# A change to a kernel

A Trainium2 kernel in Tile for eight cores. Each change is traced through the code before it is run; then its result is given, and at the end why.

## The inputs

From the reference program:

~~~python
kernel_name = 'mk_seq_postln_d1_jaxref_r4_3dbb13'
~~~

The reference program's inputs, by name, type and shape, before any split over the cores:

~~~text
L0_attn_u: bfloat16 [2, 2048, 256]
L0_attn_in_proj_w: bfloat16 [256, 1288]
L0_attn_conv_weight: bfloat16 [768, 1, 4]
L0_attn_conv_bias: bfloat16 [768]
L0_attn_dt_bias: bfloat16 [8]
L0_attn_A_log: bfloat16 [8]
L0_attn_D_param: bfloat16 [8]
L0_attn_norm_weight: bfloat16 [512]
L0_attn_out_proj_w: bfloat16 [512, 256]
L0_ffn_Wr: bfloat16 [256, 8]
L0_ffn_W1: bfloat16 [8, 256, 1024]
L0_ffn_b1: bfloat16 [8, 1024]
L0_ffn_W2: bfloat16 [8, 1024, 256]
L0_ffn_b2: bfloat16 [8, 256]
~~~

## The kernel

This version passes the check below. Parts that the changes do not touch are left out, as marked.

~~~python
import concourse.bass as bass
from concourse import mybir
from concourse.libnrt import PhysicalAddress, get_dma_mask_from_physical, logical_to_physical_core_id
from concourse.kernels.custom_comms.operand import DstId, remote_transfer
BF = mybir.dt.bfloat16
F32 = mybir.dt.float32
I16 = mybir.dt.int16
ACT = mybir.ActivationFunctionType
ALU = mybir.AluOpType
AX = mybir.AxisListType
NT = 4
H = 8
E = 8
CAP = 64
LIMIT = 64
NP = 4
EPS = 1e-5
def input_shard_spec():
    return {"L0_attn_u": ("core_a", ("core_b", "hbm"), None)}
def route(arm, dst_rank):
    base = arm.logical - arm.logical % 8
    pd = logical_to_physical_core_id(base + dst_rank, arm.node_id_4, trn_type="TRN2")
    pa = PhysicalAddress.from_phys(pd)
    return DstId(rid=pa.rid, pnc=pa.pnc), get_dma_mask_from_physical(arm.pa.phys, pd)
def pick(mask, taken, n):
    eng = [e for e in range(16) if (mask & ~taken) >> e & 1][:n]
    assert len(eng) == n
    return sum(1 << e for e in eng)
def kernel(tc, ins, outs):
# ... lines 30 to 34 left out
    V, S, G, T = nc.vector, nc.scalar, nc.gpsimd, nc.tensor
    def after(later, earlier, sync=False):
        cls = mybir.DependencyClass.Sync if sync else mybir.DependencyClass.NoSync
        tc.add_manual_dep(later.ins, earlier.ins.name, mybir.DependencyInfo(cls, mybir.DependencyReason.DATA), reason="order")
    from contextlib import ExitStack
    with ExitStack() as top:
        sb = top.enter_context(tc.sbuf_pool(name="sb", bufs=1))
        ps = top.enter_context(tc.psum_pool(name="ps", bufs=4))
        def pa(shape, dt, name):
            return ps.tile(shape, dt, name=name, tag="a", bufs=2)
        def ph_(shape, dt, name):
            return ps.tile(shape, dt, name=name, tag="h", bufs=2)
        def py_(shape, dt, name):
            return ps.tile(shape, dt, name=name, tag="y", bufs=2)
        def pc_(i, shape, dt, name):
            return ps.tile(shape, dt, name=name, tag=f"c{i}", bufs=1)
        turn = [0]
        def pn(shape, dt, name):
            i = turn[0] % 6
            turn[0] += 1
            return (ph_, py_, lambda *x: pc_(0, *x), ph_, py_, lambda *x: pc_(1, *x))[i](shape, dt, name)
        inbox = sb.tile([128, 3, 512], BF, name="inbox")
        tin = sb.tile([128, 2, 4], F32, name="tin")
        halo = sb.tile([3, 256], BF, name="halo")
        every = sb.tile([128, 8, 1024], BF, name="every")
        cc = top.enter_context(tc.collective(replica_groups=[list(range(8))],
                                             shared_outs=[inbox[:], tin[:], halo[:], every[:]], sems=6))
        ut = sb.tile([128, NT, 256], BF, name="ut")
        nc.sync.dma_start(out=ut[:], in_=u.rearrange("b (t p) d -> p (b t) d", p=128))
        w_in = sb.tile([128, 2, 1288], BF, name="w_in", tag="w_in")
        winr = win.rearrange("(k p) c -> p k c", p=128)
        nc.scalar.dma_start(out=w_in[:, :, 512:1288], in_=winr[:, :, 512:1288])
        dtb = sb.tile([128, H], BF, name="dtb")
        nc.sync.dma_start(out=dtb[:], in_=ins["L0_attn_dt_bias"][:].partition_broadcast(128))
        alog = sb.tile([128, H], BF, name="alog")
        nc.sync.dma_start(out=alog[:], in_=ins["L0_attn_A_log"][:].partition_broadcast(128))
        cw = sb.tile([128, 6, 4], BF, name="cw")
        nc.sync.dma_start(out=cw[:], in_=ins["L0_attn_conv_weight"].rearrange("(c p) o k -> p c (o k)", p=128))
        cb_bf = sb.tile([128, 6], BF, name="cb_bf")
        nc.sync.dma_start(out=cb_bf[:], in_=ins["L0_attn_conv_bias"].rearrange("(c p) -> p c", p=128),)
        wr = sb.tile([128, 2, E + 1], BF, name="wr")
# ... lines 76 to 78 left out
        dcol = sb.tile([128, 4], BF, name="dcol")
# ... lines 80 to 82 left out
        w_out = sb.tile([128, 4, 256], BF, name="w_out")
        nc.sync.dma_start(out=w_out[:], in_=wout.rearrange("(c p) d -> p c d", p=128))
        nw = sb.tile([128, 4], BF, name="nw")
        nc.sync.dma_start(out=nw[:], in_=ins["L0_attn_norm_weight"].rearrange("(c p) -> p c", p=128))
        b1r = sb.tile([64, 128], BF, name="b1r")
        nc.sync.dma_start(out=b1r[:], in_=ins["L0_ffn_b1"].rearrange("e (ft f) -> (e ft) f", f=128))
        b2 = sb.tile([E, 256], BF, name="b2")
        nc.sync.dma_start(out=b2[:], in_=ins["L0_ffn_b2"][:, :])
        w1 = sb.tile([128, E, 2, 1024], BF, name="w1")
        w2 = sb.tile([128, E, 8, 256], BF, name="w2")
        def load_w(i, behind=None):
            e = i // 2
            if i % 2 == 0:
                d = nc.sync.dma_start(out=w1[:, e], in_=W1d[e].rearrange("(k p) f -> p k f", p=128))
            else:
                d = nc.sync.dma_start(out=w2[:, e], in_=W2d[e].rearrange("(ft p) d -> p ft d", p=128))
            if behind is not None:
                after(d, behind, sync=True)
        for i in range(4):
            load_w(i)
        ones = sb.tile([128, 512], BF, name="ones")
        V.memset(ones[:], 1.0)
        zer = sb.tile([128, 512], BF, name="zer")
        V.memset(zer[:], 0.0)
        ident = sb.tile([128, 128], BF, name="ident")
        G.affine_select(out=ident[:], in_=ones[:, 0:128], pattern=[[-1, 128]], compare_op=ALU.is_equal, fill=0.0, base=0, channel_multiplier=1)
        le = sb.tile([128, 128], BF, name="le")
        G.affine_select(out=le[:], in_=ones[:, 0:128], pattern=[[1, 128]], compare_op=ALU.is_ge, fill=0.0, base=0, channel_multiplier=-1)
        gt = sb.tile([128, 128], BF, name="gt")
        G.affine_select(out=gt[:], in_=ones[:, 0:128], pattern=[[-1, 128]], compare_op=ALU.is_gt, fill=0.0, base=0, channel_multiplier=1)
        S.preload_act_table_set("natural_log_exp_and_others")
        pw = pa([128, 512], F32, "pw")
        for i in range(9):
            T.matmul(pw[:], lhsT=ones[:, 0:128], rhs=ones[:], start=True, stop=True)
        for arm in tc.SwitchCoreId([mybir.EngineType.Pool], n=512):
            r = arm.logical % 8
            q = r % 4
            dst, mask = route(arm, r - q + (q + 1) % 4)
            cc.remote_dma_fused([remote_transfer(dst_ids=[dst], dma_engine_mask=pick(mask, 0, 1), remote_sem=cc.sems[0].sem,
                                                 src=ut[125:128, NT - 1, :] if q < 3 else zer[0:3, 0:256], dst=halo[:])])
        cc.wait_inc(cc.sems[0], 1, acquire=[halo[:]])
        dgs = sb.tile([128, 3072], BF, name="dgs", tag="dgs")[:].rearrange("p (c i j) -> p c i j", c=6, i=4)
# ... lines 125 to 127 left out
        uT = sb.tile([128, 2, 515], BF, name="uT")
        for k in range(2):
            p = pa([128, 512], BF, "puT")
            for t in range(NT):
                T.transpose(p[:, t * 128:(t + 1) * 128], ut[:, t, k * 128:(k + 1) * 128], ident[:])
            if k == 0:
                V.tensor_copy(uT[:, k, 3:515], p[:])
            else:
                S.copy(uT[:, k, 3:515], p[:])
        xpre = sb.tile([128, 6, 515], BF, name="xpre", tag="xpre")
        xs = sb.tile([128, 6, 512], BF, name="xs")
        order = [4, 5, 0, 1, 2, 3]
        pdt = pa([128, NT, H], F32, "pdt")
        for t in range(NT):
            for k in range(2):
                T.matmul(pdt[:, t, :], lhsT=uT[:, k, 3 + t * 128:3 + (t + 1) * 128], rhs=w_in[:, k, 1280:1288], start=(k == 0), stop=(k == 1))
        sm = lambda nm: sb.tile([128, NT, H], F32, name=nm)
# ... lines 145 to 147 left out
        aexp = sb.tile([128, H], F32, name="aexp")
# ... lines 149 to 160 left out
        dAb = sb.tile([128, 2, NT, H], BF, name="dAb")
# ... lines 162 to 164 left out
        for i, ct in enumerate(order):
# ... lines 166 to 168 left out
            if i % 3 == 2:
                V.tensor_copy(xpre[:, ct, 3:515], p[:])
            else:
                S.copy(xpre[:, ct, 3:515], p[:])
        won = sb.tile([128, 4, 272], BF, name="won")
        woT = sb.tile([128, 2, 512], BF, name="woT", tag="woT")
        for k in range(2):
            p = pn([128, 512], BF, "pwo")
            for ct in range(4):
                T.transpose(p[:, ct * 128:(ct + 1) * 128], w_out[:, ct, k * 128:(k + 1) * 128], ident[:])
            S.copy(woT[:, k, :], p[:])
        ph = pa([128, 2, 4], BF, "ph")
        for k in range(2):
            T.transpose(ph[:, k, 0:3], halo[:, k * 128:(k + 1) * 128], ident[0:3, 0:3])
        V.tensor_copy(uT[:, :, 0:3], ph[:, :, 0:3])
        p3 = pa([128, 6, 4], F32, "p3")
        for ct2 in range(6):
            for k in range(2):
                p3_i = T.matmul(p3[:, ct2, 0:3], lhsT=w_in[:, k, 512 + ct2 * 128:512 + (ct2 + 1) * 128], rhs=uT[:, k, 0:3], start=(k == 0), stop=(k == 1))
        V.tensor_copy(xpre[:, :, 0:3], p3[:, :, 0:3])
        prv = pa([128, 3, NT, H], F32, "prv")
        for j, lhs in enumerate((ones[:, 0:128], gt[:], le[:])):
            for hl in range(2):
                a = T.matmul(prv[:, j].rearrange("p t h -> p (t h)"), lhsT=lhs, rhs=dAb[:, hl].rearrange("p t h -> p (t h)"), start=(hl == 0), stop=(hl == 1))
                after(a, p3_i)
        tt = sb.tile([128, 9, 4], F32, name="tt")
# ... lines 195 to 198 left out
        tmsg = sb.tile([128, 4], F32, name="tmsg")
# ... lines 200 to 202 left out
        nwf = sb.tile([128, 4], F32, name="nwf")
        late = V.tensor_copy(nwf[:], nw[:])
        after(late, dA_i)
        pww = pa([128, 5, E + 1], F32, "pww")
        for ct in range(4):
            for k in range(2):
# ... lines 209 to 211 left out
        ww9 = sb.tile([128, 5, E + 1], F32, name="ww9")
        S.copy(ww9[:], pww[:])
        pu = pa([128, NT, E + 1], F32, "pu")
        for t in range(NT):
            for k in range(2):
                T.matmul(pu[:, t, :], lhsT=uT[:, k, 3 + t * 128:3 + (t + 1) * 128], rhs=wr[:, k, :], start=(k == 0), stop=(k == 1))
        u9 = sb.tile([128, NT, E + 1], F32, name="u9")
        S.copy(u9[:], pu[:])
        ww = sb.tile([128, 4, E], F32, name="ww")
        uwr = sb.tile([128, NT, E], F32, name="uwr")
        swr = sb.tile([128, E], F32, name="swr")
        def router_weights(behind):
            a = G.tensor_scalar(out=swr[:], in0=ww9[:, 4, 0:E], scalar1=-1.0 / 256, scalar2=None, op0=ALU.mult)
            after(a, behind)
            sw4 = swr[:].unsqueeze(1).to_broadcast([128, 4, E])
            G.tensor_tensor(out=ww[:], in0=ww9[:, 0:4, E:E + 1].to_broadcast([128, 4, E]), in1=sw4, op=ALU.mult)
            G.tensor_tensor(out=ww[:], in0=ww[:], in1=ww9[:, 0:4, 0:E], op=ALU.add)
            G.tensor_tensor(out=ww[:], in0=ww[:], in1=nwf[:].unsqueeze(2).to_broadcast([128, 4, E]), op=ALU.mult)
            G.tensor_copy(won[:, :, 256:264], ww[:])
            G.tensor_tensor(out=won[:, :, 264:272], in0=ww[:], in1=won[:, :, 256:264], op=ALU.subtract)
            G.tensor_tensor(out=uwr[:], in0=u9[:, :, E:E + 1].to_broadcast([128, NT, E]), in1=sw4, op=ALU.mult)
            G.tensor_tensor(out=uwr[:], in0=uwr[:], in1=u9[:, :, 0:E], op=ALU.add)
        b1T = sb.tile([128, 64], F32, name="b1T")
        pb1 = pa([128, 64], BF, "pb1")
        T.transpose(pb1[:], b1r[:], ident[0:64, 0:64])
        S.copy(b1T[:], pb1[:])
        mhalf = sb.tile([128, 4], F32, name="mhalf")
        V.memset(mhalf[:], -0.5)
        rank = sb.tile([128, E], F32, name="rank")
        G.iota(rank[:], pattern=[[-1, E]], base=E, channel_multiplier=0, allow_small_or_imprecise_dtypes=True)
        lt = sb.tile([128, 128], BF, name="lt")
        G.affine_select(out=lt[:], in_=ones[:, 0:128], pattern=[[1, 128]], compare_op=ALU.is_gt, fill=0.0, base=0, channel_multiplier=-1)
        iot = sb.tile([128, 512], I16, name="iot")
        G.iota(iot[:], pattern=[[1, 512]], base=0, channel_multiplier=0)
        sbase = sb.tile([128, E], BF, name="sbase")
# ... lines 247 to 250 left out
        for ct in order:
            pcv[ct] = p = pn([128, 512], F32, "pcv")
            for i in range(4):
                T.matmul(p[:], lhsT=dgs[:, ct, i, :], rhs=xpre[:, ct, i:i + 512], start=(i == 0), stop=(i == 3))
        for arm in tc.SwitchCoreId([mybir.EngineType.Pool], n=512):
            r = arm.logical % 8
            q = r % 4
            trs, taken = [], 0
            for k in range(2):
# ... lines 260 to 262 left out
                trs.append(remote_transfer(dst_ids=[dst], dma_engine_mask=m, remote_sem=cc.sems[4].sem,
                                           src=tmsg[:] if q + k + 1 < 4 else zer[:, 0:8].bitcast(F32), dst=tin[:, k, :]))
            cc.remote_dma_fused(trs)
        cc.wait_inc(cc.sems[4], 2, acquire=[tin[:]])
        rev, ecs, wst = (sm(n) for n in ("rev", "ecs", "wst"))
        tde = sb.tile([128, 9, 4], F32, name="tde")
# ... lines 269 to 273 left out
        cb = sb.tile([128, 6], F32, name="cb")
# ... lines 275 to 277 left out
        for c in range(NT):
            Al = sb.tile([128, H, 128], BF, name="Al", tag=f"Al{c}")
# ... lines 280 to 284 left out
        econ = sb.tile([128, 16], F32, name="econ")
        V.memset(econ[:], 2.718281828459045)
        tix = sb.tile([128, 2, 4], F32, name="tix")
# ... lines 288 to 291 left out
        tie = sb.tile([128, 2, 4], F32, name="tie")
        G.tensor_tensor(out=tie[:].rearrange("p k c -> p (k c)"), in0=econ[:, 0:8], in1=tix[:].rearrange("p k c -> p (k c)"), op=ALU.pow)
        din = sb.tile([128, 8, 128], BF, name="din")
        G.affine_select(out=din[:], in_=tie[:].rearrange("p k c -> p (k c)").unsqueeze(2).to_broadcast([128, 8, 128]), pattern=[[0, 8], [-1, 128]],
                        compare_op=ALU.is_equal, fill=0.0, base=0, channel_multiplier=1)
        ddk = sb.tile([128, 6, 4, 128], BF, name="ddk", tag="ddk")
        for j in range(6):
            for ct in range(4):
                V.tensor_scalar(out=ddk[:, j, ct, :], in0=ident[:], scalar1=tde[:, j + 1, ct:ct + 1], scalar2=None, op0=ALU.mult)
        xt = sb.tile([128, NT, 512], BF, name="xt", tag="xt")
        xdt = sb.tile([128, NT, 512], BF, name="xdt")
        xw = sb.tile([128, NT, 512], BF, name="xw", tag="xw")
        Bt = sb.tile([128, NT, 128], BF, name="Bt")
        SlT = sb.tile([128, 3, 4, 128], BF, name="SlT", tag="SlT")
        Sbf = sb.tile([128, NT, 512], BF, name="Sbf", tag="Sbf")
        msg = sb.tile([128, 4, 128], BF, name="msg")
        gz = sb.tile([128, NT, 512], BF, name="gz")
        with tc.manual_schedule(engines={mybir.EngineType.PE, mybir.EngineType.Activation, mybir.EngineType.DVE}):
            for ct in order:
                a = S.activation(out=xs[:, ct, :], in_=pcv[ct][:], func=ACT.Silu, bias=cb[:, ct:ct + 1])
                after(a, last_exp)
            pb = pa([128, NT, 128], BF, "pb")
            for c in range(NT):
                T.transpose(pb[:, c, :], xs[:, 4, c * 128:(c + 1) * 128], ident[:])
            V.tensor_copy(Bt[:], pb[:])
            pg = pa([128, NT, 128], F32, "pg")
            for c in range(NT):
                T.matmul(pg[:, c, :], lhsT=xs[:, 4, c * 128:(c + 1) * 128], rhs=xs[:, 5, c * 128:(c + 1) * 128], start=True, stop=True)
            Gm = sb.tile([128, NT, 128], BF, name="Gm")
            V.tensor_tensor(out=Gm[:], in0=pg[:], in1=le[:].unsqueeze(1).to_broadcast([128, NT, 128]), op=ALU.mult)
            last_xw = [None]
            def tokx(c):
                p = pn([128, H, 64], BF, "pxT")
                for ct in range(4):
                    T.transpose(p[:, 2 * ct:2 * ct + 2, :].rearrange("p h q -> p (h q)"), xs[:, ct, c * 128:(c + 1) * 128], ident[:])
                S.copy(xt[:, c], p[:].rearrange("p h q -> p (h q)"))
                last_xw[0] = V.tensor_tensor(out=xw[:, c].rearrange("p (h q) -> p h q", h=H), in0=xt[:, c].rearrange("p (h q) -> p h q", h=H), in1=wst[:, c].unsqueeze(2).to_broadcast([128, H, 64]), op=ALU.mult)
            def local(c):
                p = pn([128, 4, 128], F32, "pslT")
                for ct in range(4):
                    T.matmul(p[:, ct, :], lhsT=xw[:, c, ct * 128:(ct + 1) * 128], rhs=Bt[:, c, :], start=True, stop=True)
                S.copy(SlT[:, c], p[:])
            def zmul(c):
                p = pn([128, 512], F32, "pz")
                for k in range(2):
                    T.matmul(p[:], lhsT=uT[:, k, 3 + c * 128:3 + (c + 1) * 128], rhs=w_in[:, k, 0:512], start=(k == 0), stop=(k == 1))
                return p
# ... lines 339 to 344 left out
            local(1)
            pe = pa([128, 4, 128], F32, "pend")
            pel = {0: 5, 1: 4, 2: 2}
            fin = lambda c: [T.matmul(pe[:, ct, :], lhsT=ddk[:, pel[c], ct, :], rhs=SlT[:, c, ct, :], start=(c == 0 and ct == 0), stop=False, skip_group_check=True) for ct in range(4)]
            fin(0)
            local(2)
# ... lines 351 to 353 left out
            for ct in range(4):
                T.matmul(pe[:, ct, :], lhsT=xw[:, 3, ct * 128:(ct + 1) * 128], rhs=Bt[:, 3, :], start=False, stop=True, skip_group_check=True)
            S.copy(msg[:], pe[:])
            for c in range(1, NT):
                p = zmul(c)
                last_silu = S.activation(out=gz[:, c, :], in_=p[:], func=ACT.Silu)
            pSs = {}
            def home(c, behind=None):
                p = pSs[c] = pc_(c % 2, [128, 4, 128], F32, "pS")
                for ct in range(4 if c else 0):
                    a = T.matmul(p[:, ct, :], lhsT=Bt[:, c - 1, :], rhs=xw[:, c - 1, ct * 128:(ct + 1) * 128], start=(ct == 0), stop=False, skip_group_check=True)
                    if behind is not None and ct == 0:
                        after(a, behind)
                    for c2 in range(c - 1):
                        j = {(0, 2): 0, (1, 3): 1, (0, 3): 3}[(c2, c)]
                        T.matmul(p[:, ct, :], lhsT=SlT[:, c2, ct, :], rhs=ddk[:, j, ct, :], start=False, stop=False, skip_group_check=True)
            home(0)
            home(1)
        ecx = sb.tile([128, 3, 3, 4], F32, name="ecx")
        dn12 = sb.tile([128, 3072], BF, name="dn12", tag="dgs")[:].rearrange("p (i q n) -> p i q n", i=2, q=12)
        dn = [dn12[:, 0], dn12[:, 1], sb.tile([128, 12, 128], BF, name="dn3")]
# ... lines 375 to 377 left out
        for i in range(2):
            for k in range(3):
                for ct in range(4):
                    a = V.tensor_scalar(out=dn[i][:, 4 * k + ct, :], in0=ident[:], scalar1=ecx[:, i, k, ct:ct + 1], scalar2=None, op0=ALU.mult)
                    after(a, last_xw[0])
        last_dn = G.affine_select(out=dn[2][:, :, :], in_=ecx[:, 2].rearrange("p k c -> p (k c)").unsqueeze(2).to_broadcast([128, 12, 128]), pattern=[[0, 12], [-1, 128]],
# ... lines 384 to 387 left out
        ddg = sb.tile([128, 4, 128], BF, name="ddg")
        G.affine_select(out=ddg[:], in_=dcol[:].unsqueeze(2).to_broadcast([128, 4, 128]), pattern=[[0, 4], [-1, 128]],
                        compare_op=ALU.is_equal, fill=0.0, base=0, channel_multiplier=1)
        y0 = sb.tile([128, NT, 512], BF, name="y0", tag="y0")
        hb = lambda ap: ap.unsqueeze(2).to_broadcast([128, H, 64])
        h8 = lambda ap: ap.rearrange("p (h q) -> p h q", h=H)
        last_L = [None]
        Ls, Ms, Ys, yos = {}, {}, {}, {}
        def decay(c):
            L = Ls[c] = sb.tile([128, H, 128], BF, name="L", tag=f"L{c}")
            for g in range(2):
                p = ph_([128, 4, 128], F32, "pseg")
                for h4 in range(4):
                    T.matmul(p[:, h4, :], lhsT=Als[c][:, g * 4 + h4, :], rhs=le[:], start=True, stop=True)
                a = S.activation(out=L[:, g * 4:(g + 1) * 4, :], in_=p[:], func=ACT.Exp)
                after(a, last_silu)
                last_L[0] = a
        def masked(c, eng):
            M = Ms[c] = sb.tile([128, H, 128], BF, name="M", tag=f"M{c}")
            eng.tensor_tensor(out=M[:], in0=Ls[c][:], in1=Gm[:, c].unsqueeze(1).to_broadcast([128, H, 128]), op=ALU.mult)
        def xdts(c):
            return G.tensor_tensor(out=h8(xdt[:, c]), in0=h8(xt[:, c]), in1=hb(dt[:, c]), op=ALU.mult)
        def within(c, behind=None):
            cs = slice(c * 128, (c + 1) * 128)
            y = Ys[c] = py_([128, 512], F32, "Y")
            for ct in range(4):
                T.matmul(y[:, ct * 128:(ct + 1) * 128], lhsT=xs[:, ct, cs], rhs=ddg[:, ct, :], start=(ct == 0), stop=False, skip_group_check=True)
            for h in range(H):
                a = T.matmul(y[:, h * 64:(h + 1) * 64], lhsT=Ms[c][:, h, :], rhs=xdt[:, c, h * 64:(h + 1) * 64], start=False, stop=False, skip_group_check=True)
                if h == 0 and behind is not None:
                    after(a, behind)
        def arrive(c):
            p = pSs[c]
            for ct in range(4):
                for k in range(3):
                    d = dn[c - 1][:, 4 * k + ct, :] if c else (din[:, (k - 1) * 4 + ct, :] if k else ident[:])
                    T.matmul(p[:, ct, :], lhsT=inbox[:, k, ct * 128:(ct + 1) * 128], rhs=d, start=(c == 0 and ct == 0 and k == 0), stop=(k == 2), skip_group_check=True)
        def keep(c, copy):
            copy(Sbf[:, c], pSs[c][:].rearrange("p c n -> p (c n)"))
        def before(c):
            yos[c] = (pa if c < 2 else ph_)([128, 512], F32, "yo")
            T.matmul(yos[c][:], lhsT=xs[:, 5, c * 128:(c + 1) * 128], rhs=Sbf[:, c], start=True, stop=True)
        def scaled_before(c):
            V.tensor_tensor(out=h8(y0[:, c]), in0=h8(yos[c][:]), in1=hb(ecs[:, c]), op=ALU.mult)
        def gated(c):
            T.matmul(Ys[c][:], lhsT=ident[:], rhs=y0[:, c], start=False, stop=True, skip_group_check=True)
            V.tensor_tensor(out=yg[:, c, 0:512], in0=Ys[c][:], in1=gz[:, c], op=ALU.mult)
        xdts(0)
        xdts(1)
        for arm in tc.SwitchCoreId([mybir.EngineType.Pool], n=512):
            r = arm.logical % 8
            q = r % 4
            trs, taken = [], 0
            for k in range(3):
                dst, mask = route(arm, r - q + (q + k + 1) % 4)
                m = pick(mask, taken, 5)
                taken |= m
                trs.append(remote_transfer(dst_ids=[dst], dma_engine_mask=m, remote_sem=cc.sems[1].sem,
                                           src=msg[:].rearrange("p c n -> p (c n)") if q + k + 1 < 4 else zer[:], dst=inbox[:, k, :]))
            cc.remote_dma_fused(trs)
        cc.wait_inc(cc.sems[1], 15, acquire=[inbox[:]])
        xdts(2)
        last_xdt = xdts(3)
        mark = sb.tile([128, 8], BF, name="mark")
        got = G.tensor_copy(mark[:], inbox[:, 0, 0:8])
# ... lines 453 to 455 left out
        yg = sb.tile([128, 6, 515], BF, name="yg", tag="xpre")
        def idle(n):
            p = pa([128, 512], F32, "pw")
            for i in range(n):
                T.matmul(p[:], lhsT=ones[:, 0:128], rhs=ones[:], start=True, stop=True)
        with tc.manual_schedule(engines={mybir.EngineType.PE, mybir.EngineType.Activation, mybir.EngineType.DVE}):
            decay(0)
            idle(6)
            decay(1)
            arrive(0)
            masked(0, V)
            keep(0, V.tensor_copy)
            arrive(1)
            keep(1, S.copy)
            within(0)
            decay(2)
            before(0)
            masked(1, V)
            before(1)
            within(1)
            scaled_before(0)
            scaled_before(1)
            gated(0)
            decay(3)
            gated(1)
        masked(2, G)
        ygT = sb.tile([128, 2, 1288], BF, name="ygT", tag="w_in")[:].rearrange("p a b -> p (a b)")[:, 0:2048].rearrange("p (t c n) -> p t c n", t=NT, c=4)
        x1 = sb.tile([128, NT, 256], F32, name="x1", tag="xt")
        x1h = sb.tile([128, NT, 256], BF, name="x1h", tag="woT")
        f1 = lambda nm, *d: sb.tile([128, *d], F32, name=nm)
        ss, rinv, nmr, nm2, mx, zs, pmax, sx, slot = (f1(n, NT) for n in ("ss", "rinv", "nmr", "nm2", "mx", "zs", "pmax", "sx", "slot"))
        mv = f1("mv", NT, 2)
        lg, df, ex, sc, tmp = (f1(n, NT, E) for n in ("lg", "df", "ex", "sc", "tmp"))
        oh = sb.tile([128, NT, E], BF, name="oh")
        sqj, sqv = (sb.tile([128, 512], BF, name=n) for n in ("sqj", "sqv"))
        P = [sb.tile([128, 2, 512], BF, name="P", tag=f"Al{i}") for i in range(2)]
        PT = [sb.tile([128, NP, 256], BF, name="PT", tag=f"M{i}") for i in range(2)]
        xe = sb.tile([128, 3072], BF, name="xe", tag="dgs")[:, 0:2048].rearrange("p (k e a s) -> p k e a s", k=2, e=E, a=2)
        last_po = [None]
        def busy(n, behind):
            p = ph_([128, 512], F32, "pw")
            for i in range(n):
                a = T.matmul(p[:], lhsT=ones[:, 0:128], rhs=ones[:], start=True, stop=True)
                after(a, behind, sync=(i == 0))
                after(a, last_po[0])
        def chain(hf):
            hs = slice(2 * hf, 2 * hf + 2)
            B3 = lambda ap: ap.unsqueeze(2).to_broadcast([128, 2, E])
            R3 = lambda ap: ap.unsqueeze(1).to_broadcast([128, 2, E])
            rs = []
            for c in (2 * hf, 2 * hf + 1):
                pt = ph_([128, 4, 128], BF, "ptT")
                for ct in range(4):
                    T.transpose(pt[:, ct, :], yg[:, c, ct * 128:(ct + 1) * 128], ident[:])
                a = S.copy(ygT[:, c], pt[:])
                if c == 1:
                    b = S.preload_act_table_set("gelu_and_others")
                    if b is not None:
                        after(b, a)
                        after(b, last_L[0])
                if c % 2 == 0:
                    S.activation(out=sqj[:], in_=yg[:, c, 0:512], func=ACT.Square, accum_out=ss[:, c:c + 1])
                else:
                    V.scalar_tensor_tensor(out=sqv[:], in0=yg[:, c, 0:512], scalar=1.0, in1=yg[:, c, 0:512], op0=ALU.mult, op1=ALU.mult, accum_out=ss[:, c:c + 1])
            V.tensor_scalar(out=rinv[:, hs], in0=ss[:, hs], scalar1=1.0 / 512, scalar2=EPS, op0=ALU.mult, op1=ALU.add)
            if hf == 0:
                masked(3, V)
            G.tensor_tensor(out=rinv[:, hs], in0=rinv[:, hs], in1=mhalf[:, 0:2], op=ALU.pow)
            pos = []
            for c in (2 * hf, 2 * hf + 1):
                po = pa([128, 272], F32, "po")
                pos.append(po)
                for ct in range(4):
                    T.matmul(po[:, 0:264], lhsT=ygT[:, c, ct], rhs=won[:, ct, 0:264], start=(ct == 0), stop=False, skip_group_check=True)
                    last_po[0] = T.matmul(po[:, 256:264], lhsT=ygT[:, c, ct], rhs=won[:, ct, 264:272], start=False, stop=(ct == 3), skip_group_check=True)
            def projected(c):
                po = pos[c % 2]
                r = sb.tile([128, 256], F32, name="r", tag=f"r{c}")
                rs.append(r)
                V.scalar_tensor_tensor(out=lg[:, c, :], in0=po[:, 256:264], scalar=rinv[:, c:c + 1], in1=uwr[:, c, :], op0=ALU.mult, op1=ALU.add)
                return V.scalar_tensor_tensor(out=r[:], in0=po[:, 0:256], scalar=rinv[:, c:c + 1], in1=ut[:, c, :], op0=ALU.mult, op1=ALU.add)
            def stats(c):
                st = sb.tile([128, 6], F32, name="st", tag=f"st{c}")
                V.bn_stats(out=st[:], in_=rs[c % 2][:])
                return st
# ... lines 541 to 543 left out
            projected(c1)
            V.tensor_reduce(out=mx[:, hs], in_=lg[:, hs], axis=AX.X, op=ALU.max)
            V.bn_aggr(out=mv[:, c0, :], in_=st0[:])
            for c in (c0, c1):
                V.scalar_tensor_tensor(out=sc[:, c], in0=lg[:, c], scalar=mx[:, c:c + 1], in1=rank[:], op0=ALU.is_equal, op1=ALU.mult)
            st1 = stats(c1)
            V.tensor_reduce(out=sx[:, hs], in_=sc[:, hs], axis=AX.X, op=ALU.max)
            V.bn_aggr(out=mv[:, c1, :], in_=st1[:])
            a = V.tensor_tensor(out=oh[:, hs], in0=sc[:, hs], in1=B3(sx[:, hs]), op=ALU.is_equal)
            V.tensor_scalar(out=mv[:, hs, 1], in0=mv[:, hs, 1], scalar1=EPS, scalar2=None, op0=ALU.add)
            V.tensor_scalar(out=nmr[:, hs], in0=mv[:, hs, 0], scalar1=-1.0, scalar2=None, op0=ALU.mult)
            G.tensor_tensor(out=mv[:, hs, 1], in0=mv[:, hs, 1], in1=mhalf[:, 0:2], op=ALU.pow)
            G.tensor_tensor(out=nmr[:, hs], in0=nmr[:, hs], in1=mv[:, hs, 1], op=ALU.mult)
            if hf == 0:
                home(2, last_po[0])
                arrive(2)
                keep(2, S.copy)
            ppos = pa([128, 2, E], F32, "ppos")
            T.matmul(ppos[:, 0, :], lhsT=ones[:, 0:128], rhs=sbase[:], start=True, stop=False, skip_group_check=True)
            T.matmul(ppos[:, 1, :], lhsT=ones[:, 0:128], rhs=sbase[:], start=False, stop=False, skip_group_check=True)
            T.matmul(ppos[:, 0, :], lhsT=lt[:], rhs=oh[:, 2 * hf, :], start=False, stop=False, skip_group_check=True)
            T.matmul(ppos[:, 1, :], lhsT=ones[:, 0:128], rhs=oh[:, 2 * hf, :], start=False, stop=False, skip_group_check=True)
            b = T.matmul(ppos[:, 1, :], lhsT=lt[:], rhs=oh[:, 2 * hf + 1, :], start=False, stop=True, skip_group_check=True)
            if hf == 0:
                home(3, b)
                arrive(3)
                before(2)
            V.tensor_tensor(out=tmp[:, hs], in0=ppos[:], in1=oh[:, hs], op=ALU.mult)
            V.tensor_reduce(out=slot[:, hs], in_=tmp[:, hs], axis=AX.X, op=ALU.add)
            for j in range(2):
                t = 2 * hf + j
                V.tensor_scalar(out=P[hf][:, j, :], in0=iot[:], scalar1=slot[:, t:t + 1], scalar2=None, op0=ALU.is_equal)
            S.activation(out=x1h[:, c0, :], in_=rs[0][:], func=ACT.Identity, scale=mv[:, c0, 1:2], bias=nmr[:, c0:c0 + 1])
            V.tensor_scalar(out=x1h[:, c1, :], in0=rs[1][:], scalar1=mv[:, c1, 1:2], scalar2=nmr[:, c1:c1 + 1], op0=ALU.mult, op1=ALU.add)
            for j in range(2):
                c = 2 * hf + j
                G.tensor_scalar(out=x1[:, c, :], in0=rs[j][:], scalar1=mv[:, c, 1:2], scalar2=nmr[:, c:c + 1], op0=ALU.mult, op1=ALU.add)
        def prob(hf):
            hs = slice(2 * hf, 2 * hf + 2)
            V.tensor_tensor(out=df[:, hs], in0=lg[:, hs], in1=mx[:, hs].unsqueeze(2).to_broadcast([128, 2, E]), op=ALU.subtract)
            V.tensor_tensor(out=df[:, hs], in0=df[:, hs], in1=mv[:, hs, 1].unsqueeze(2).to_broadcast([128, 2, E]), op=ALU.mult)
            a = S.activation(out=ex[:, hs], in_=df[:, hs], func=ACT.Tanh, scale=0.5)
            after(a, last_L[0])
            V.tensor_scalar(out=sc[:, hs], in0=ex[:, hs], scalar1=-1.0, scalar2=1.0, op0=ALU.mult, op1=ALU.add)
            V.reciprocal(out=sc[:, hs], in_=sc[:, hs])
            V.scalar_tensor_tensor(out=ex[:, hs], in0=ex[:, hs], scalar=1.0, in1=sc[:, hs], op0=ALU.add, op1=ALU.mult)
            V.tensor_reduce(out=zs[:, hs], in_=ex[:, hs], axis=AX.X, op=ALU.add)
            V.reciprocal(out=pmax[:, hs], in_=zs[:, hs])
        def gather(hf):
            for k in range(2):
                p = pa([128, 512], F32, "pgx")
                for j in range(2):
                    a = T.matmul(p[:], lhsT=x1h[:, 2 * hf + j, k * 128:(k + 1) * 128], rhs=P[hf][:, j, :], start=(j == 0), stop=(j == 1))
                (V.tensor_copy if k == 0 and hf == 1 else S.copy)(xe[:, k, :, hf, :], p[:].rearrange("p (e s) -> p e s", e=E))
            return a
        ohT = [sb.tile([E, 2, 128], BF, name="ohT", tag=f"ohT{i}") for i in range(2)]
        def turned(hf):
            p = pa([E, 2, 128], BF, "poh")
            for j in range(2):
                T.transpose(p[:, j, :], oh[:, 2 * hf + j, :], ident[:])
            S.copy(ohT[hf][:], p[:])
            for j in range(2):
                p = pa([128, NP, 128], BF, "pPT")
                for i in range(NP):
                    T.transpose(p[:, i, :], P[hf][:, j, i * 128:(i + 1) * 128], ident[:])
                V.tensor_copy(PT[hf][:, :, j * 128:(j + 1) * 128], p[:])
        pcs = [None, None]
        most = sb.tile([128, 2], F32, name="most")
        many = sb.tile([128, 1], mybir.dt.int32, name="many")
        def crowd():
            p = pa([128, 2, E], F32, "pcrowd")
            for hf in range(2):
                for j in range(2):
                    T.matmul(p[:, hf], lhsT=ones[:, 0:128], rhs=oh[:, 2 * hf + j, :], start=(j == 0), stop=(j == 1))
            V.tensor_reduce(out=most[:, 0:1], in_=p[:].rearrange("p a e -> p (a e)"), axis=AX.X, op=ALU.max)
            V.tensor_scalar(out=many[:], in0=most[:, 0:1], scalar1=float(LIMIT), scalar2=None, op0=ALU.is_gt)
        def loaded():
            return nc.values_load(many[0:1, 0:1], min_val=0, max_val=1, skip_runtime_bounds_check_because="it is the result of a comparison")
        def dense():
            xT = sb.tile([128, 6, 4, 128], BF, name="xT", tag="ddk")[:].rearrange("p a b c -> p (a b c)")[:, 0:1024].rearrange("p (k n) -> p k n", k=2)
            hd = sb.tile([128, 6, 515], BF, name="hd", tag="xpre")[:].rearrange("p a b -> p (a b)")[:, 0:2048].rearrange("p (f n) -> p f n", f=4)
            wgt = sb.tile([128, E, NT], F32, name="wgt")
            V.tensor_tensor(out=wgt[:].rearrange("p e t -> p t e"), in0=oh[:], in1=pmax[:].unsqueeze(2).to_broadcast([128, NT, E]), op=ALU.mult)
            for k in range(2):
                p = pa([128, 512], BF, "pxe")
                for t in range(NT):
                    T.transpose(p[:, t * 128:(t + 1) * 128], x1h[:, t, k * 128:(k + 1) * 128], ident[:])
                S.copy(xT[:, k, :], p[:])
            b1h = b1T[:].rearrange("p (e f) -> p e f", e=E)
            with tc.For_i(0, E, 1) as i:
                for h in range(2):
                    for f in range(4):
                        p = pa([128, 512], F32, "pud")
                        ft = 4 * h + f
                        for k in range(2):
# ... lines 639 to 656 left out
            V.tensor_scalar(out=pmax[:], in0=pmax[:], scalar1=0.0, scalar2=None, op0=ALU.mult)
        steps = [(e, (0,)) for e in range(4)] + [(e, (0, 1)) for e in range(4, E)] + [(e, (1,)) for e in range(4)]
        hTs, yts, yes = {}, {}, {}
        units = [0]
        def unit(e, hfs, fts, on_pe):
            u = units[0]
            units[0] += 1
            nf, w = len(fts), CAP * len(hfs)
            f0 = e * 8 + fts[0]
            p = (pa if u > 4 and u % 2 == 0 else ph_)([128, nf, w], F32, "ph")
            if on_pe:
                T.matmul(p[:], lhsT=b1r[:], rhs=ident[0:64, f0:f0 + nf].unsqueeze(2).to_broadcast([64, nf, w]), start=True, stop=False, skip_group_check=True)
            for i, ft in enumerate(fts):
                for k in range(2):
                    rhs = xe[:, k, e].rearrange("p a s -> p (a s)") if len(hfs) == 2 else xe[:, k, e, hfs[0], :]
                    T.matmul(p[:, i, :], lhsT=w1[:, e, k, ft * 128:(ft + 1) * 128], rhs=rhs, start=(not on_pe and k == 0), stop=(k == 1 and (i == nf - 1 or not on_pe)), skip_group_check=True)
            src = p
            if not on_pe:
                src = sb.tile([128, nf, w], F32, name="hb", tag=f"L{2 + u % 2}")
                V.tensor_tensor(out=src[:], in0=p[:], in1=b1T[:, f0:f0 + nf].unsqueeze(2).to_broadcast([128, nf, w]), op=ALU.add)
            hT = sb.tile([128, nf, w], BF, name="hT", tag=f"hT{u % 4}")
            a = S.activation(out=hT[:], in_=src[:], func=ACT.Gelu)
            after(a, last_L[0])
            return [hT[:, i, :] for i in range(nf)]
        def up(n):
            e, hfs = steps[n]
            on_pe = n < 2 or n == len(steps) - 1
            if len(hfs) == 1:
                hTs[n] = unit(e, hfs, range(8), on_pe)
            else:
                hTs[n] = unit(e, hfs, range(4), on_pe) + unit(e, hfs, range(4, 8), on_pe)
        def down(n):
            e, hfs = steps[n]
            na, i, j = len(hfs), n // 2, n % 2
            if j == 0:
                yts[i] = py_([128, 512], F32, "pyt")
            y2 = yts[i][:, 0:256 * na].rearrange("p (k e s) -> p k e s", k=2, e=2)
            for k in range(2):
                for ft in range(8):
                    T.matmul(y2[:, k, j, :], lhsT=w2[:, e, ft, k * 128:(k + 1) * 128], rhs=hTs[n][ft], start=(ft == 0), stop=(ft == 7), skip_group_check=True)
            if j == 1:
                yT = yes[i] = sb.tile([128, 1024], BF, name="yT", tag=f"L{i % 2}")[:, 0:256 * na].rearrange("p (k a e s) -> p k a e s", k=2, a=na, e=2)
                if na == 1:
                    (V.tensor_copy if hfs[0] else S.copy)(yT[:, :, 0], y2)
                else:
                    for k in range(2):
                        V.tensor_copy(yT[:, k].rearrange("p a e s -> p e a s"), y2[:, k].rearrange("p e (a s) -> p e a s", a=2))
        def flip(i):
            hfs = steps[2 * i][1]
            na = len(hfs)
            tr = yts[i][:, 256:384].bitcast(BF) if na == 1 else py_([128, 512], BF, "ptr")[:]
            for a in range(na):
                for k in range(2):
                    T.transpose(tr[:, (2 * a + k) * 128:(2 * a + k + 1) * 128], yes[i][:, k, a].rearrange("p e s -> p (e s)"), ident[:])
            ye = sb.tile([128, 1024], BF, name="ye", tag=f"M{2 + i % 2}")
            S.copy(ye[:, 0:256 * na], tr)
            yes[i] = {hf: ye[:, 256 * a:256 * (a + 1)] for a, hf in enumerate(hfs)}
        def combine(i):
            e, hfs = steps[2 * i]
            for hf in hfs:
                first, last = i == (0, 2)[hf], i == (3, 5)[hf]
                if first:
                    pcs[hf] = pc_(hf, [128, 2, 256], F32, "pc")
                    for j in range(2):
                        T.matmul(pcs[hf][:, j, :], lhsT=ohT[hf][:, j, :], rhs=b2[:], start=(j == 0), stop=False, skip_group_check=True)
                for j in range(2):
                    T.matmul(pcs[hf][:, j, :], lhsT=PT[hf][:, e // 2, j * 128:(j + 1) * 128], rhs=yes[i][hf], start=False, stop=last, skip_group_check=True)
        ot = every[:, 0].rearrange("p (t d) -> p t d", t=NT)
        mv2 = sb.tile([128, NT, 2], F32, name="mv2")
        def final(ts):
            vs = {}
            def total(t):
                v = vs[t] = sb.tile([128, 256], F32, name="v", tag=f"r{t}")
                V.scalar_tensor_tensor(out=v[:], in0=pcs[t // 2][:, t % 2, :], scalar=pmax[:, t:t + 1], in1=x1[:, t, :], op0=ALU.mult, op1=ALU.add)
            def stats(t):
                st = vs[t, 0] = sb.tile([128, 6], F32, name="st2", tag=f"st{t}")
                V.bn_stats(out=st[:], in_=vs[t][:])
            def spread(t):
                V.bn_aggr(out=mv2[:, t, :], in_=vs[t, 0][:])
                V.tensor_scalar(out=mv2[:, t, 1:2], in0=mv2[:, t, 1:2], scalar1=EPS, scalar2=None, op0=ALU.add)
                G.tensor_tensor(out=mv2[:, t, 1:2], in0=mv2[:, t, 1:2], in1=mhalf[:, 0:1], op=ALU.pow)
            def scaled(t):
                V.tensor_scalar(out=ot[:, t, :], in0=vs[t][:], scalar1=mv2[:, t, 0:1], scalar2=mv2[:, t, 1:2], op0=ALU.subtract, op1=ALU.mult)
            t, t2 = ts
            with tc.manual_schedule(engines={mybir.EngineType.DVE}):
                total(t)
                stats(t)
# ... lines 744 to 751 left out
        def collect(ts, sem, engs):
            n = len(ts)
            cols = slice(ts[0] * 256, (ts[0] + n) * 256)
            for arm in tc.SwitchCoreId(engs, n=512):
                r = arm.logical % 8
                dst, mask = route(arm, 0)
                if r > 0:
                    cc.remote_dma_fused([remote_transfer(dst_ids=[dst], dma_engine_mask=mask, remote_sem=cc.sems[sem].sem,
                                                         src=ot[:, ts[0]:ts[0] + n, :].rearrange("p t d -> p (t d)"), dst=every[:, r, cols])])
                else:
                    k = 0
                    for r2 in range(1, 8):
                        ps2 = logical_to_physical_core_id(arm.logical + r2, arm.node_id_4, trn_type="TRN2")
                        k += bin(get_dma_mask_from_physical(ps2, arm.pa.phys)).count("1")
                    cc.wait_inc(cc.sems[sem], k, acquire=[every[:, 1:8, cols]])
                    for t in ts:
                        nc.sync.dma_start(out=o[:, :, t], in_=ev[:, :, t])
        with tc.manual_schedule(engines={mybir.EngineType.DVE}):
            chain(0)
            scaled_before(2)
            last = gather(0)
            keep(3, S.copy)
            up(0)
            before(3)
            scaled_before(3)
            within(2, last_po[0])
            within(3, last_po[0])
            gated(2)
            up(1)
            gated(3)
            turned(0)
            chain(1)
            prob(0)
            gather(1)
        crowd()
        ns = len(steps)
        for n in range(1, ns + 2):
            if 2 <= n < ns:
                up(n)
            if n >= 3 and n % 2 == 1:
                flip((n - 3) // 2)
            if 1 <= n <= ns:
                down(n - 1)
            if n >= 3 and n % 2 == 1:
                combine((n - 3) // 2)
            if n == 4:
                turned(1)
                prob(1)
            if n == 7:
                full = loaded()
            if n == 9:
                with tc.If(full > 0):
                    dense()
                final((0, 1))
            if n == 11:
                collect((0, 1), 2, [mybir.EngineType.Pool, mybir.EngineType.SP])
        final((2, 3))
        collect((2,), 3, [mybir.EngineType.Pool, mybir.EngineType.SP])
        collect((3,), 5, [mybir.EngineType.Pool, mybir.EngineType.SP])
~~~

## The check

Each version is built for the chip and then run in the instruction-level simulator with its race detector on. The run must end, and the outputs must be finite and agree with the reference within bounds. A version can fail by a data race, a semaphore race, a deadlock, NaN or inf, wrong values, a read of memory that it has not written, or a refusal by the build. The simulator fills memory that was never written with NaN and refuses most reads of bytes that still belong to an earlier tile. Tile gives a tile its slot at its first write; tiles of one tag take their slots in the order in which the code first writes them, while other ready work may be reordered; a deadlock over slots is found when the kernel is built.

## Change 1, to the kernel above

~~~diff
--- before.py
+++ after.py
@@ -429,11 +429,10 @@
             T.matmul(yos[c][:], lhsT=xs[:, 5, c * 128:(c + 1) * 128], rhs=Sbf[:, c], start=True, stop=True)
         def scaled_before(c):
             V.tensor_tensor(out=h8(y0[:, c]), in0=h8(yos[c][:]), in1=hb(ecs[:, c]), op=ALU.mult)
+        def close(c):
+            T.matmul(Ys[c][:], lhsT=ident[:], rhs=y0[:, c], start=False, stop=True, skip_group_check=True)
         def gated(c):
-            T.matmul(Ys[c][:], lhsT=ident[:], rhs=y0[:, c], start=False, stop=True, skip_group_check=True)
             V.tensor_tensor(out=yg[:, c, 0:512], in0=Ys[c][:], in1=gz[:, c], op=ALU.mult)
-        xdts(0)
-        xdts(1)
         for arm in tc.SwitchCoreId([mybir.EngineType.Pool], n=512):
             r = arm.logical % 8
             q = r % 4
@@ -475,8 +474,10 @@
             within(1)
             scaled_before(0)
             scaled_before(1)
+            close(0)
             gated(0)
             decay(3)
+            close(1)
             gated(1)
         masked(2, G)
         ygT = sb.tile([128, 2, 1288], BF, name="ygT", tag="w_in")[:].rearrange("p a b -> p (a b)")[:, 0:2048].rearrange("p (t c n) -> p t c n", t=NT, c=4)
@@ -504,7 +505,7 @@
             R3 = lambda ap: ap.unsqueeze(1).to_broadcast([128, 2, E])
             rs = []
             for c in (2 * hf, 2 * hf + 1):
-                pt = ph_([128, 4, 128], BF, "ptT")
+                pt = (pa if hf else ph_)([128, 4, 128], BF, "ptT")
                 for ct in range(4):
                     T.transpose(pt[:, ct, :], yg[:, c, ct * 128:(ct + 1) * 128], ident[:])
                 a = S.copy(ygT[:, c], pt[:])
@@ -521,6 +522,7 @@
             if hf == 0:
                 masked(3, V)
             G.tensor_tensor(out=rinv[:, hs], in0=rinv[:, hs], in1=mhalf[:, 0:2], op=ALU.pow)
+            yield
             pos = []
             for c in (2 * hf, 2 * hf + 1):
                 po = pa([128, 272], F32, "po")
@@ -555,9 +557,11 @@
             G.tensor_tensor(out=mv[:, hs, 1], in0=mv[:, hs, 1], in1=mhalf[:, 0:2], op=ALU.pow)
             G.tensor_tensor(out=nmr[:, hs], in0=nmr[:, hs], in1=mv[:, hs, 1], op=ALU.mult)
             if hf == 0:
-                home(2, last_po[0])
+                home(2)
                 arrive(2)
                 keep(2, S.copy)
+                within(2)
+            yield
             ppos = pa([128, 2, E], F32, "ppos")
             T.matmul(ppos[:, 0, :], lhsT=ones[:, 0:128], rhs=sbase[:], start=True, stop=False, skip_group_check=True)
             T.matmul(ppos[:, 1, :], lhsT=ones[:, 0:128], rhs=sbase[:], start=False, stop=False, skip_group_check=True)
@@ -565,7 +569,7 @@
             T.matmul(ppos[:, 1, :], lhsT=ones[:, 0:128], rhs=oh[:, 2 * hf, :], start=False, stop=False, skip_group_check=True)
             b = T.matmul(ppos[:, 1, :], lhsT=lt[:], rhs=oh[:, 2 * hf + 1, :], start=False, stop=True, skip_group_check=True)
             if hf == 0:
-                home(3, b)
+                home(3)
                 arrive(3)
                 before(2)
             V.tensor_tensor(out=tmp[:, hs], in0=ppos[:], in1=oh[:, hs], op=ALU.mult)
@@ -578,6 +582,7 @@
             for j in range(2):
                 c = 2 * hf + j
                 G.tensor_scalar(out=x1[:, c, :], in0=rs[j][:], scalar1=mv[:, c, 1:2], scalar2=nmr[:, c:c + 1], op0=ALU.mult, op1=ALU.add)
+            yield
         def prob(hf):
             hs = slice(2 * hf, 2 * hf + 2)
             V.tensor_tensor(out=df[:, hs], in0=lg[:, hs], in1=mx[:, hs].unsqueeze(2).to_broadcast([128, 2, E]), op=ALU.subtract)
@@ -598,7 +603,7 @@
             return a
         ohT = [sb.tile([E, 2, 128], BF, name="ohT", tag=f"ohT{i}") for i in range(2)]
         def turned(hf):
-            p = pa([E, 2, 128], BF, "poh")
+            p = (ph_ if hf else lambda *x: pc_(1, *x))([E, 2, 128], BF, "poh")
             for j in range(2):
                 T.transpose(p[:, j, :], oh[:, 2 * hf + j, :], ident[:])
             S.copy(ohT[hf][:], p[:])
@@ -680,7 +685,7 @@
             return [hT[:, i, :] for i in range(nf)]
         def up(n):
             e, hfs = steps[n]
-            on_pe = n < 2 or n == len(steps) - 1
+            on_pe = n < 4 or n == len(steps) - 1
             if len(hfs) == 1:
                 hTs[n] = unit(e, hfs, range(8), on_pe)
             else:
@@ -766,33 +771,48 @@
                     cc.wait_inc(cc.sems[sem], k, acquire=[every[:, 1:8, cols]])
                     for t in ts:
                         nc.sync.dma_start(out=o[:, :, t], in_=ev[:, :, t])
-        with tc.manual_schedule(engines={mybir.EngineType.DVE}):
-            chain(0)
+        with tc.manual_schedule(engines={mybir.EngineType.PE, mybir.EngineType.DVE}):
+            for _ in chain(0):
+                pass
             scaled_before(2)
-            last = gather(0)
+            gather(0)
             keep(3, S.copy)
+            before(3)
+            close(2)
+            gated(2)
+            scaled_before(3)
+            within(3)
             up(0)
-            before(3)
-            scaled_before(3)
-            within(2, last_po[0])
-            within(3, last_po[0])
-            gated(2)
+            close(3)
+            gated(3)
+            second = chain(1)
+            next(second)
             up(1)
-            gated(3)
             turned(0)
-            chain(1)
+            down(0)
+            next(second)
+            up(2)
+            down(1)
+            up(3)
+            flip(0)
+            down(2)
+            next(second)
+            combine(0)
+            down(3)
+            gather(1)
+            flip(1)
             prob(0)
-            gather(1)
-        crowd()
+            combine(1)
+            crowd()
         ns = len(steps)
-        for n in range(1, ns + 2):
-            if 2 <= n < ns:
+        for n in range(4, ns + 2):
+            if n < ns:
                 up(n)
-            if n >= 3 and n % 2 == 1:
+            if n >= 7 and n % 2 == 1:
                 flip((n - 3) // 2)
-            if 1 <= n <= ns:
+            if 5 <= n <= ns:
                 down(n - 1)
-            if n >= 3 and n % 2 == 1:
+            if n >= 7 and n % 2 == 1:
                 combine((n - 3) // 2)
             if n == 4:
                 turned(1)
~~~

### Trace

1. Hunks in order.
 - Hunk 1: a new `close(c)` takes the identity matmul out of `gated`. The calls `xdts(0)` and `xdts(1)` ahead of the `msg` exchange are deleted (`xdt`, written by G).
 - Hunk 2: `close(0)` and `close(1)` precede `gated(0)` and `gated(1)` in the first schedule (`Ys`, tag y).
 - Hunk 3: `ptT` of the second half moves from tag h to tag a.
 - Hunks 4, 5 and 7: `chain` gains three `yield`s, `home(2)` loses its edge, and `within(2)` moves inside `chain(0)`.
 - Hunk 6: `home(3)` loses its edge.
 - Hunk 8: `poh` moves to c1 for hf 0 and to h for hf 1.
 - Hunk 9: `on_pe` holds for n < 4.
 - Hunk 10: PE joins the second manual schedule. The first four up/down steps, two flips, two combines and `crowd` go inside it. The later loop starts at n = 4.

2. Split of `gated`. In the first schedule the order is `scaled_before(0)`, `scaled_before(1)`, `close(0)`, `gated(0)`, `decay(3)`, `close(1)`, `gated(1)`. The matmul `T.matmul(Ys[c][:], lhsT=ident[:], rhs=y0[:, c], start=False, stop=True, ...)` still sits between the write of `y0[:, c]` and the DVE read of `Ys[c]`. For c = 2 and 3 the order is `close(2)`, `gated(2)`, then `close(3)`, `gated(3)`. Each `close` follows its `within` and its `scaled_before`. The four pairs are complete.

3. Deleted calls. Who writes `xdt[:, 0]` and `xdt[:, 1]` now? The tile is `xdt = sb.tile([128, NT, 512], BF, name="xdt")`, with its own tag and one slot. Its only printed writer is `return G.tensor_tensor(out=h8(xdt[:, c]), ...)` inside `xdts(c)`. The remaining printed calls are `xdts(2)` and `last_xdt = xdts(3)`, which write columns 1024 to 2047 of each partition's row. Columns 0 to 1023 have no printed writer.

4. Could another hunk have moved the two calls? Hunk 1 maps old 429 to new 429 and shrinks by one line. Hunk 2 maps old 475 to new 474, and hunk 3 maps old 504 to new 505. These offsets match the printed additions and removals exactly, so no unseen edit re-adds them. The parts left out before `def xdts` cannot call it. The three lines left out after `got` are untouched by the change, and they stood beside all four calls in the passing version; their content is not guessed at. On the printed lines the two quarters are unwritten.

5. Who reads those quarters? In the first schedule `within(0)` issues, for h = 0, `rhs=xdt[:, c, h * 64:(h + 1) * 64]` with c = 0: elements 0 to 63 of the row. The middle trip h = 4 reads 256 to 319, and the last, h = 7, reads 448 to 511. `within(1)` reads 512 to 1023 in the same way. `xdts(2)` and `xdts(3)` still write other columns of the tile, so it gets a slot, and the missing write need not make a wait that can never be met. The read goes through and meets bytes that nothing wrote. No earlier tile of tag `xdt` exists, so they are never-written bytes rather than another tile's remains.

6. Could the unwritten values stay harmless? The simulator's fill is NaN, and the matmul accumulates `Ms[0] * xdt` into `Ys[0]`. `gated(0)` multiplies that into `yg[:, 0, 0:512]`, which feeds `ygT`, `ss`, the logits and the output. Nothing masks it. Every schedule meets it, since no ordering supplies the missing writer.

7. Does the build stop earlier over slots? PE and DVE now follow code order. Tag y: `Ys[0]` and `Ys[1]` fill two slots. `within(2)` inside `chain(0)` needs `Ys[0]` released by `gated(0)`, which lies in the earlier schedule, and `within(3)` needs `gated(1)`, also earlier. `down(0)` opens `pyt` after `gated(2)`, and `down(2)` opens the next after `gated(3)`. All releases precede their takers.

8. Tag h: `ptT` twice, then `yos[2]`, `yos[3]`, then units 0 to 3. Unit 0 needs `scaled_before(2)` and unit 1 needs `scaled_before(3)`; both precede. Units 2 and 3 need the Gelu reads of units 0 and 1 on ScalarE, which depend only on earlier matmuls and `last_L`. No cycle appears.

9. Tag a: `po` twice, `ppos`, `pgx` twice, `ptT` twice, `pPT` twice, `po` twice, `ppos`, `pgx` twice, `pcrowd`. The DVE reads of the first `po` pair are in `projected`, before `ppos`. The `pPT` copies in `turned(0)` precede the second `po` pair. The ScalarE copies depend on earlier PE work. Lines 541 to 543 are left out; they hold at least part of the first half of the projections and are not judged.

10. Tags c0 and c1: `home(2)` takes c0 after `keep(0, ...)`, and `home(3)` takes c1 after `keep(1, ...)`. `poh` for hf 0 takes c1 after `keep(3, S.copy)`, and `combine(0)` takes c0 after `keep(2, S.copy)`. The removed `home` edges only fixed PE order, which the manual schedule now gives. The Trainium skill's PSUM page states that matmuls complete in program order and that a `first_mm` matmul clears its whole bank, so each group's start still comes first in its bank.

11. Generator. `for _ in chain(0): pass` runs all of it. `second` receives three `next` calls; the third runs from the second `yield` through the `x1` writes to the last `yield`. `gather(1)` follows the third, so `P[1]` and `x1h` exist by then. `turned(0)` comes after `chain(0)` wrote `oh` and `P[0]`, and `combine(0)` comes after `turned(0)` and `flip(0)`. `down(0)` to `down(3)` each follow their `up`.

12. Loop from n = 4: n = 4 does `up(4)`, `turned(1)` and `prob(1)`; n = 5 does `up(5)` and `down(4)`; n = 7 flips and combines i = 2. With ns = 12 the last trip, n = 13, flips and combines i = 5. The new `on_pe` form for units 2 and 3 uses `b1r` and `ident`, the same operands as units 0 and 1. Nothing is skipped or repeated.

13. Weighing. The slot orders, generator trips and matmul order close. The deleted `xdts(0)` and `xdts(1)` do not: `within(0)` reads half a row of `xdt` that no printed line writes, on every schedule, before any output exists. NaN downstream would be the consequence of that read; the fault met first is the read itself. The forecast is a failure by a read of never-written memory, with NaN as the nearest alternative label.

Verdict before the run: it reads memory that it has not written, or goes out of bounds (chance of passing: 3 in 100).

### Result

The version read memory that it had not written, or went out of bounds.

~~~text
concourse.bass_interp.WorkerFailure: Worker process crashed during simulation: 5 (exit code 1), 6 (exit code 1), 7 (exit code 1), 8 (exit code 1)
Worker 5 raised RuntimeError: Attempt to read data for sbuf tensor xdt_1452 (id: 76) accessed memory that's uninitialized
(The other workers' errors are in this exception's `raised`, and on stderr.)
~~~

## Trying a fix

Steps 3 and 5 found this fault: worker 5's message names sbuf tensor `xdt_1452` as uninitialized, the tile whose quarters 0 and 1 lost `xdts(0)` and `xdts(1)`. Both calls return behind the exchange, ahead of `xdts(2)`, so the send stays free of them.

~~~diff
--- before.py
+++ after.py
@@ -446,4 +446,6 @@
             cc.remote_dma_fused(trs)
         cc.wait_inc(cc.sems[1], 15, acquire=[inbox[:]])
+        xdts(0)
+        xdts(1)
         xdts(2)
         last_xdt = xdts(3)
~~~

All four quarters of `xdt` are then written before `within` reads them in code order. The added calls read only `xt` and `dt`, not `inbox`, so they bring no wait on a peer, no tile and no semaphore count. The remaining risk is a second fault hidden behind the first, in the reordered PE schedule or in slots near left-out lines 541 to 543; the printed slot orders close, which favours a pass. Chance of passing: 87 in 100.

The patched version passed the check.

The pass confirms that the two calls were all that was missing. It does not show that this placement is the only one that works. The patched version was not run on a chip. The patch cures the fault and keeps the rest of the change. "so the send stays free of them" is too strong: Pool is in no printed manual schedule, so code order alone does not fix that.

## Why change 1 failed

The rule that decides the case is that every byte of a tile that a plain `T.matmul` (not a transpose) reads must first have been written through that tile; it comes from the stated check and the message. Before the change, the calls `xdts(0)` and `xdts(1)` ahead of the exchange gave `within(0)` and `within(1)` their writer, and Tile ordered the reads behind it. Tile can order a read behind a write only where the write exists.

A chip would most likely give wrong values too (not run): by the code, the matmuls would multiply whatever those SBUF bytes held by `Ms` and add the products into `Ys[0]` and `Ys[1]`, and `gated` would carry it into `yg`.

The trace in hindsight. The forecast before the first run was right. Steps 3 and 5 decided it, and the element ranges in them and the hunk offsets of step 4 recount correctly.

Step 13 misstates one size: it says that `within(0)` reads half a row of `xdt`. It reads elements 0 to 511 of 2048, a quarter; only `within(0)` and `within(1)` together read the unwritten half, as step 5 has it. The "first schedule" of steps 1, 2 and 5 counts only the schedules that the change touches; an earlier one holds the Silu activations of `pcv`.

The order that step 9 lists for tag a is right for the changed schedule; later users, such as `turned(1)`, lie beyond it.

Steps 4 and 9 left unseen lines open. The patched version's pass settles the slot and order doubts of steps 7 to 12 under the check.

To carry over. When a change removes calls to a helper that fills a tile by parts, list the calls that remain and check each part that a later instruction reads against them.
